# A change to a kernel

A Trainium2 kernel in raw Bass. Each change is traced through the code before it is run; then its result is given, and at the end why.

## The inputs

The reference program's inputs, by name, type and shape:

~~~text
x: float32 [6250, 64]
src: int32 [200000]
dst: int32 [200000]
edge_attr_32: float32 [200000, 32]
edge_type_4: int32 [200000]
L0_gnn_W: float32 [4, 64, 64]
L0_gnn_b: float32 [4, 64]
L0_gnn_w_ih: float32 [192, 64]
L0_gnn_w_hh: float32 [192, 64]
L0_gnn_b_ih: float32 [192]
L0_gnn_b_hh: float32 [192]
L1_gnn_W: float32 [64, 64]
L1_gnn_a: float32 [1, 128]
L3_gnn_u: float32 [16, 1]
L3_gnn_W1: float32 [97, 128]
L3_gnn_b1: float32 [128]
L3_gnn_W2: float32 [128, 64]
L3_gnn_b2: float32 [64]
~~~

## The kernel

This version passes the check below. Parts that the changes do not touch are left out, as marked.

~~~python
import concourse.bass as bass
from concourse import mybir
from contextlib import ExitStack
from itertools import count
from math import prod
F32 = mybir.dt.float32
BF16 = mybir.dt.bfloat16
F16 = mybir.dt.float16
I32 = mybir.dt.int32
ALU = mybir.AluOpType
ACT = mybir.ActivationFunctionType
AX = mybir.AxisListType
P = 128
N = 6250
NB = 49
NP = NB * P
D = 64
FA = 32
KT = 4
STEPS = 4
E = 200000
EC = 1568
# ... lines 23 to 28 left out
STR = 4
SW = 996
W = STR * SW
TW = 4096
NOREC = 255 * 512
QP = 120
GR = 25
HP = P // 2
ROWS = (GR + 1) * HP * QP
XB = GR * HP * QP
XN = 112
BT = 8
NBT = EC // BT
MW = NB + P
# ... lines 43 to 55 left out
        self.eng, self.sem, self.n, self.base = eng, sem, 0, 0
# ... lines 57 to 65 left out
def build(nc, x, src, dst, attr, etype, W0, b0, wih, whh, bih, bhh, W1g, a1, u3, W13, b13, W23, b23, out):
# ... lines 67 to 78 left out
    def sems(st, *names):
        made_here = [nc.alloc_semaphore(n) for n in names]
        st.held += made_here
        return made_here
    def dma_sems(*names):
        return [nc.alloc_semaphore(n) for n in names]
    made = count()
    def sb(st, name, shape, dt=F32):
        return st.enter_context(nc.sbuf_tensor(f"{name}_{next(made)}", shape, dt))
    ps_all = top.enter_context(nc.psum_tensor("ps_all", [P, 8 * 512], F32))
    def bank(b, n=1):
        return ps_all[:, b * 512:(b + n) * 512]
# ... lines 91 to 96 left out
    def later(i, at):
        return not isinstance(i, int) or i >= at
    with top:
        rec_d = nc.dram_tensor("rec_d", (P * W + DUM, 1), I32).ap()
        cnt_d = [nc.dram_tensor(f"cnt{k}_d", (ROWS, 512), F16).ap() for k in range(2)]
# ... lines 102 to 108 left out
        row_d = nc.dram_tensor("row_d", (RB * P * P,), BF16).ap()
# ... lines 110 to 124 left out
        dsT = dsP[0:1, 0:W].bitcast(I32)
        ioH = sb(early, "ioH", [P, 512], F16)
        idH = sb(early, "idH", [P, P], F16)
        with ExitStack() as rank:
# ... lines 129 to 137 left out
            identb = sb(rank, "identb", [P, P], BF16)
# ... lines 139 to 141 left out
            hist = sb(rank, "hist", [NB, NBT, MW], F16)
# ... lines 143 to 148 left out
            with Phase() as ph:
                (s_c, s_m, s_ld, s_df, s_def, s_v, s_z) = sems(
# ... lines 151 to 178 left out
                def _(sp):
                    sp.wait_ge(s_m, 3)
                    for tile, a in ((srcI, src), (dstI, dst), (etI, etype)):
                        sp.dma_start(tile[0:P - 1, :], a[0:(P - 1) * EC].rearrange("(p c) -> p c", c=EC)).then_inc(s_ld, 16)
                        sp.dma_start(tile[P - 1:P, 0:TAIL], a[(P - 1) * EC:E].rearrange("(p c) -> p c", p=1)).then_inc(s_ld, 16)
                    sp.wait_ge(s_df, 2)
                    sp.dma_start(rec_d[0:P * W, :].rearrange("(p w) a -> p (w a)", p=P), dflt[:, :]).then_inc(s_def, 16)
                    for half in range(2):
                        extra = cnt_d[half][XB:ROWS, :].rearrange("(p q) c -> p q c", q=QP)
                        for k in range(XN // 7):
                            sp.dma_start(extra[:, 7 * k:7 * k + 7, :],
                                         zc[0:HP, :].rearrange("p (q c) -> p q c", c=512)).then_inc(s_def, 16)
                    sp.wait_ge(s_def, 16 * (1 + 2 * (XN // 7)))
                @block.vector
                def _(dve):
# ... lines 194 to 197 left out
                    dve.tensor_copy(identb[:, :], ident[:, :])
                    dve.wait_ge(s_ld, 96)
# ... lines 200 to 210 left out
                    dve.scalar_tensor_tensor(trash[:, :], ioC[:, :], float(P * W), flag[:, :], ALU.add, ALU.mult)
                    link(dve.scalar_tensor_tensor(trash2[:, :], ioC[:, :], float(E), flag[:, :], ALU.add, ALU.mult))
            with Phase() as ph:
                s_mk = sems(ph, "b_marks0", "b_marks1")
# ... lines 215 to 220 stand in the diff
                zero = sb(ph, "zero", [P, 256])
                OH = dsP[0:NB, :]
                win = sb(ph, "win", [P, 32])
                six = sb(ph, "six", [P, 1])
                cnt = sb(ph, "cnt", [NB, NB])
                cntI = sb(ph, "cntI", [NB, NB], I32)
                nw = sb(ph, "nw", [NB, NB])
                h2 = sb(ph, "h2", [NB, P])
# ... lines 229 to 233 left out
                GT = sb(ph, "GT", [P, 35, 100])
# ... lines 235 to 241 left out
                    sb(ph, n, [P, 32]) for n in ("wsel", "nsel", "val", "jj", "j15", "sst", "q1", "same", "main", "last",
                                                 "xs", "xi", "f1", "f2", "blk"))
                sameH = sb(ph, "sameH", [P, 32], F16)
                (i1, i2, destI) = (sb(ph, n, [P, 32], I32) for n in ("i1", "i2", "destI"))
# ... lines 246 to 254 stand in the diff
                def _(pool):
                    pool.iota(ioW, [[1, TW]], base=0, channel_multiplier=0,
                              allow_small_or_imprecise_dtypes=True).then_inc(s_c, 1)
                    pool.iota(win[:, :], [[1, 32]], base=0, channel_multiplier=32,
# ... lines 259 to 262 left out
                def _(sp):
                    sp.wait_ge(s_rc, 4)
                    rows = row_d.rearrange("(b c p) -> c b p", c=P, p=P)
                    sp.dma_start(rows[:, 0:RB - 1, :], rowS[:, 0:RB - 1, :]).then_inc(s_rd, 16)
                    sp.dma_start(rows[0:EC - (RB - 1) * P, RB - 1, :], rowS[0:EC - (RB - 1) * P, RB - 1, :]).then_inc(s_rd, 16)
# ... lines 268 to 273 left out
                def _(dve):
                    link = Chain(dve, s_v)
                    link(dve.memset(zero[:, :], 0.0))
                    for h in range(2):
                        marks(dve, h, h * BT).then_inc(s_mk[h], 1)
                    with dve.Fori(1, NBT // 2) as i:
# ... lines 280 to 291 stand in the diff
                    dve.tensor_reduce(rs[:, 0:1], nw[:, :], AX.X, ALU.add)
                    dve.tensor_reduce(rs[:, 1:2], h2[:, :], AX.X, ALU.add).then_inc(s_ps, 1)
                    link(dve.tensor_tensor_scan(exs[:, :], nw[:, :], zero[0:NB, 0:NB], 0.0, ALU.add, ALU.add))
                    dve.tensor_tensor(exs[:, :], exs[:, :], nw[:, :], ALU.subtract)
                    link(dve.tensor_tensor_scan(st2[:, :], h2[:, :], zero[0:NB, 0:P], 0.0, ALU.add, ALU.add))
                    link(dve.tensor_tensor(st2[:, :], st2[:, :], h2[:, :], ALU.subtract))
# ... lines 298 to 306 left out
                    dve.tensor_scalar(base[:, NB:MW], st2[:, :], 1024.0, None, ALU.add).then_inc(s_G, 1)
# ... lines 308 to 351 left out
                    dve.tensor_reduce(tot[:, :], xs[:, :], AX.X, ALU.add).then_inc(s_tt, 1)
# ... lines 353 to 383 left out
                    dve.tensor_copy(st_src[:, :], bank(1)[:, 0:NB])
                    link(dve.tensor_copy(cn_src[:, :], bank(1)[:, 64:64 + NB]))
                @block.tensor
                def _(pe):
                    def counted(i, h):
                        pe.wait_ge(s_mk[h], i + 1)
                        if later(i, 1):
                            pe.wait_ge(s_kp[h], i)
                        for j in range(BT):
                            mm = pe.matmul(psC[h], S[h][:, j, :], M[h][:, j, :], start=j == 0, stop=j == BT - 1)
                        mm.then_inc(s_us[h], 1)
                    for b in range(RB):
                        n = min(P, EC - b * P)
# ... lines 397 to 407 stand in the diff
                    pe.wait_ge(s_G, 1)
                    pe.wait_ge(s_oh, 1)
                    ov = OH[:, :].rearrange("s (w c) -> s c w", c=32)
# ... lines 411 to 415 left out
                    pe.matmul(psH[:, 204:205], tri[:, :], tot[:, :], start=True, stop=True,
                              skip_group_check=True).then_inc(s_xo, 1)
                    pe.wait_ge(s_gt, 1)
                    pe.transpose(bank(1)[:, 0:NB], st2[:, :], ident[0:NB, 0:NB])
                    pe.transpose(bank(1)[:, 64:64 + NB], h2[:, :], ident[0:NB, 0:NB])
# ... lines 421 to 427 left out
                def _(act):
                    for k in range(4):
# ... lines 430 to 432 left out
                        act.activation(rowS[0:m, k * 4:k * 4 + n, :],
                                       bank(3 + k)[0:m, 0:n * P].rearrange("p (b e) -> p b e", e=P), ACT.Copy).then_inc(s_rc, 1)
                    with act.Fori(0, NBT // 2) as i:
                        for h in range(2):
                            act.wait_ge(s_us[h], i + 1)
                            act.sem_inc(s_tick, 1)
                            act.activation(hist[:, bass.ds(i * 2 + h, 1), :].rearrange("s a c -> s (a c)"), psC[h],
                                           ACT.Copy).then_inc(s_kp[h], 1)
                    act.wait_ge(s_bt, 1)
                    for b in range(7):
                        n = 2 if b == 6 else 5
                        cp = act.activation(GT[:, b * 5:b * 5 + n, :], psT[:, b, 0:n * 100].rearrange("p (c k) -> p c k", k=100),
                                            ACT.Copy)
                    cp.then_inc(s_gt, 1)
            with Phase() as ph:
                s_mk = sems(ph, *(f"c_marks{k}" for k in range(4)))
                s_pos = sems(ph, *(f"c_placed{k}" for k in range(4)))
                s_sc = dma_sems(*(f"c_scattered{k}" for k in range(4)))
                s_rk = sems(ph, *(f"c_rows{k}" for k in range(4)))
                (s_tick, s_v, s_b, s_sT, s_G, s_Gm, s_pa, s_pb, s_ha, s_hb, s_Q, s_prod) = sems(
# ... lines 453 to 474 left out
                def _(sp):
                    sp.dma_start(keys_d, srcF[:, :]).then_inc(s_kd, 16)
                    def rows(u, b):
# ... lines 478 to 483 left out
                    sp.dma_start(dsT[:, :].rearrange("a (i q u) -> a i q u", q=STR, u=4),
                                 dest_d[0:W].rearrange("(a q i u) -> a i q u", a=1, q=STR, u=4)).then_inc(s_tb, 16)
# ... lines 486 to 495 left out
                def column(j):
                    at = (j % 2) * MW
                    return psQ[j // 4][:, (j % 4) // 2, at:at + MW]
                @block.tensor
                def _(pe):
# ... lines 501 to 506 left out
                    def tallied(k, b, j):
                        return pe.matmul(psH[k][0:NB, :], S[b][:, j, :], M[b][:, j, :], start=False, stop=True,
                                         skip_group_check=True)
                    def looked(b, h, j):
                        pe.matmul(column(j), sT[b][:, j, :], (pre[j] if j else lohi[h])[:, :], start=True, stop=False,
                                  skip_group_check=True)
                        return pe.matmul(column(j), Gm[h][:, j, :], M[b][:, j, :], start=False, stop=True,
                                         skip_group_check=True)
# ... lines 515 to 581 left out
                def _(dve):
# ... lines 583 to 597 left out
                    def read(i, b, half):
                        h = b % 2
                        dve.wait_ge(s_Q, (i * 4 + b) * 2 + half + 1)
                        for j in range(half * 4, half * 4 + 4):
                            q = column(j)
                            to = pq[half][:, j % 4, :]
# ... lines 604 to 651 left out
                def _(pool):
                    pool.iota(ioH[:, :], [[1, 512]], base=0, channel_multiplier=0, allow_small_or_imprecise_dtypes=True)
                    with pool.Fori(0, NBT // 4) as i:
                        for c in range(2):
                            pool.wait_ge(s_pos[2 * c], i + 1)
                            pool.wait_ge(s_pos[2 * c + 1], i + 1)
                            pool.sem_inc(s_tick, 1)
                            for b in (2 * c, 2 * c + 1):
                                for j in range(BT):
                                    pool.indirect_dma_start(rec_d, bass.IndirectOffsetOnAxis(posS[b][:, j:j + 1], 0),
                                                            payS[b][:, j:j + 1], None).then_inc(s_sc[b], 16)
                    for b in range(4):
                        pool.wait_ge(s_sc[b], 16 * BT * (NBT // 4))
        with Phase() as ph:
            s_sd = sems(ph, "d_marks0", "d_marks1")
            s_mk = sems(ph, *(f"d_keys{q}" for q in range(STR)))
# ... lines 668 to 674 stand in the diff
            slT = [sb(ph, f"slT{h}", [P, STR, 4], F16) for h in range(2)]
            kkT = [sb(ph, f"kkT{h}", [P, STR, 4]) for h in range(2)]
            Sw = [sb(ph, f"Sw{h}", [P, STR, P], F16) for h in range(2)]
            Dw = [sb(ph, f"Dw{h}", [P, STR, P], F16) for h in range(2)]
            Kw = [[sb(ph, f"Kw{q}{h}", [P, 512], F16) for h in range(2)] for q in range(STR)]
            R = [[sb(ph, f"R{q}{u}", [P, 512], F16) for u in range(4)] for q in range(STR)]
            ps = [[bank(q * 2 + h) for h in range(2)] for q in range(STR)]
            block = ph.enter_context(nc.Block())
            IT = SW // 4
            recV = rec[:, :].rearrange("p (q w) -> p q w", q=STR)
            smV = smT[:, :].rearrange("p (q w) -> p q w", q=STR)
            @block.vector
            def _(dve):
                link = Chain(dve, s_v)
                for q in range(STR):
                    link(dve.memset(R[q][3][:, :], 0.0))
# ... lines 691 to 696 left out
                def marks(i, u, free, k=0):
                    h = u % 2
                    w = i * 4 + u
                    if free is not None:
                        for q in range(STR):
                            dve.wait_ge(s_mm[q], free)
                    dve.tensor_tensor(Sw[h][:, :, :], across(ioH[:, 0:P], STR),
                                      slT[k][:, :, u:u + 1].broadcast_to((P, STR, P)), ALU.is_equal).then_inc(s_sd[h], 1)
                    dve.tensor_tensor(Dw[h][:, :, :], across(idH[:, :], STR),
                                      smV[:, :, bass.ds(w, 1)].broadcast_to((P, STR, P)), ALU.mult).then_inc(s_sd[h], 1)
                    for q in range(STR):
# ... lines 708 to 713 left out
                dve.wait_ge(s_ld, 16)
                n0 = link.base + link.n
                with dve.Fori(1, IT) as i:
                    link.enter(i - 1, 2)
                    dve.wait_ge(s_sd[1], i * 4)
                    dve.wait_ge(s_mk[STR - 1], i * 4)
                    decoded(i, 0)
# ... lines 721 to 740 stand in the diff
                def turn(i, u):
                    h = u % 2
                    pe.wait_ge(s_sd[h], i * 4 + (u // 2 * 2 + 2))
                    for q in range(STR):
                        pe.wait_ge(s_mk[q], i * 4 + (u + 1))
                        if later(i, 1) or u >= 2:
                            pe.wait_ge(s_ev[q], i * 4 + (u - 1))
                        pe.matmul(ps[q][h], Sw[h][:, q, :], Kw[q][h][:, :], start=True, stop=False)
                    for q in range(STR):
                        if later(i, 1) or u >= 1:
                            pe.wait_ge(s_ev[q], i * 4 + u)
                        pe.matmul(ps[q][h], Dw[h][:, q, :], R[q][(u + 3) % 4][:, :], start=False,
                                  stop=True).then_inc(s_mm[q], 1)
                for u in range(4):
                    turn(0, u)
                with pe.Fori(1, IT) as i:
                    for u in range(4):
                        turn(i, u)
# ... lines 759 to 773 stand in the diff
                sp.dma_start(recV[:, :, 0:4], recs[:, :, 0:4]).then_inc(s_ld0, 16)
                sp.dma_start(recV[:, :, 4:SW], recs[:, :, 4:SW]).then_inc(s_ld, 16)
                stores(sp, mybir.EngineType.SP, 0, s_even)
                for k in range(4 * STR):
                    sp.wait_ge(s_even[k], 16 * IT)
                    sp.wait_ge(s_odd[k], 16 * IT)
            @block.gpsimd
            def _(pool):
                stores(pool, mybir.EngineType.Pool, 1, s_odd)
        early.close()
        X = sb(top, "X", [P, NB, D])
        def norm_tiles(st, tag):
            return [sb(st, tag + n, s) for n, s in (("t3", [P, NB, D]), ("m1", [P, NB]), ("v1", [P, NB]), ("sd", [P, NB]))]
        def norm_dve(dve, link, feat, tiles, s_var, s_dev):
            t3, m1, v1, sd = tiles
            link(dve.tensor_reduce(m1[:, :], X[:, :, :], AX.X, ALU.add))
# ... lines 790 to 807 left out
        class Scans:
            def __init__(self, st, lo, hi):
                self.lo, self.hi = lo, hi
                (self.s_us, self.s_pv) = sems(st, "k_used", "k_before")
                self.s_in = sems(st, "k_slab0", "k_slab1")
                self.s_wr = sems(st, "k_stored0", "k_stored1")
# ... lines 814 to 823 left out
            def pool_load(self, pool, i, k):
                pool.dma_start(self.slab[k][:, :, :], self.sv[:, bass.ds(i * SLAB, SLAB), :]).then_inc(self.s_in[k], 16)
# ... lines 826 to 842 left out
            def first(self, dve, link):
# ... lines 844 to 870 left out
        class Sorted:
# ... lines 872 to 891 left out
            def more(self, pool, n):
                rows, cols = [nc.values_load_multi_w_load_instructions(
                    exT[0:1, bass.ds(n + at, 1)], engines=(mybir.EngineType.Pool,), min_val=0,
                    max_val=(NB - 1) * P)[1][0] for at in (P, 2 * P)]
# ... lines 896 to 946 left out
        with l0:
            H3 = [sb(l0, f"H3{k}", [P, NB, 3 * D], BF16) for k in range(2)]
            AGH = sb(l0, "AGH", [P, NP])
# ... lines 950 to 954 left out
            with Phase() as ph:
# ... lines 956 to 969 left out
                def _(pool):
                    pool.memset(raw[:, :, :], 0.0).then_inc(s_z, 1)
                    pool.memset(BK[:, :, :], 0.0).then_inc(s_z, 1)
                    pool.memset(X[:, NB - 1, :], 0.0).then_inc(s_z, 1)
                    pool.memset(S[:, :, 0:D], 0.0).then_inc(s_z, 1)
                @block.sync
                def _(sp):
                    sp.wait_ge(s_z, 4)
                    sp.dma_start(X[:, 0:NB - 1, :], x[0:(NB - 1) * P, :].rearrange("(b p) f -> p b f", p=P)).then_inc(s_ld, 16)
                    sp.dma_start(X[0:N - (NB - 1) * P, NB - 1, :], x[(NB - 1) * P:N, :]).then_inc(s_ld, 16)
                    W0v = W0.rearrange("k h d -> (k h) d")
                    for dst_ap, src_ap in (
# ... lines 982 to 987 left out
                        sp.dma_start(dst_ap, src_ap).then_inc(s_ld, 16)
                    for t in range(4):
                        sp.dma_start(BK[32 * t:32 * t + 1, :, :],
                                     b0[t // 2 * 2:t // 2 * 2 + 2, :].rearrange("(a k) h -> a k h", a=1)).then_inc(s_ld, 16)
                @block.tensor
                def _(pe):
                    pe.wait_ge(s_ld, 16 * 16)
# ... lines 995 to 1010 left out
                def _(act):
                    norm_act(act, tiles, s_var, s_dev)
                    act.wait_ge(s_f, 1)
                    act.activation(H3[0][:, :, 0:D], feat, ACT.Copy).then_inc(s_p0, 1)
                    for i in range(NL):
                        act.wait_ge(s_tr, i + 1)
                        act.activation(AGH[:, i * LOT * P:(i + 1) * LOT * P].rearrange("p (k m) -> p k m", m=P),
                                       pst[i % 2][:, 0:LOT, :], ACT.Copy).then_inc(s_cp, 1)
                        if i == 2:
                            act.wait_ge(s_r1, 1)
                            act.activation(H3[0][:, :, D:2 * D], rest[:, :, :], ACT.Copy).then_inc(s_p1, 1)
                @block.vector
                def _(dve):
                    link = Chain(dve, s_v)
                    dve.memset(onesB[:, :], 1.0)
                    dve.wait_ge(s_ld, 16 * 16)
                    norm_dve(dve, link, feat, tiles, s_var, s_dev)
                    dve.sem_inc(s_f, 1)
                    dve.wait_ge(s_tp, 1)
                    dve.tensor_copy(Wg[:, :].rearrange("p (k m) -> p k m", k=2), psw[:, 0:2, :])
                    for u in range(2):
                        rows = slice(u * D, (u + 1) * D)
                        dve.tensor_copy(Wt[rows, :, :].rearrange("p k m -> p (k m)"), psw[rows, 2 + u, :])
# ... lines 1034 to 1036 left out
                    dve.sem_inc(s_r1, 1)
                    dve.wait_ge(s_p1, 1)
                    dve.tensor_tensor(H3[0][:, :, 2 * D:3 * D], rest[:, :, :], H3[0][:, :, D:2 * D], ALU.subtract)
            def gnn_step(st):
                first, final = st == 0, st == STEPS - 1
                lots = {0: (0, 17, None), 1: (17, 33, (0, 56)), 2: (33, 49, (56, XN))}.get(st)
                Hc, Hn = H3[st % 2], H3[(st + 1) % 2]
                with Phase() as ph:
                    t = f"f{st}_"
                    s_ld = sems(ph, *(t + f"load{b}" for b in range(4)))
                    s_us = sems(ph, *(t + f"used{b}" for b in range(4)))
                    (s_b, s_hx, s_xm, s_xa, s_xt, s_xd, s_ax, s_T, s_agg, s_gt, s_sig, s_tt, s_tan, s_h, s_tr, s_p0, s_r1,
                     s_p1, s_p2, s_hl, s_tick, s_v) = sems(ph, *(t + n for n in (
# ... lines 1050 to 1056 stand in the diff
                    tt, nn = (sb(ph, n, [P, 256]) for n in ("tt", "nn"))
                    r1 = sb(ph, "r1", [P, 2, D])
                    acc = [bank(0), bank(1)]
                    psA = bank(2)
                    psX = [bank(2), bank(6)]
                    psC = [bank(3), bank(4)]
                    psRZ, psN = bank(5), bank(6)
                    psTr = bank(7)[:, 0:256].rearrange("p (u m) -> p u m", u=2)
                    if first:
                        s_cs, s_bb, s_xs, s_bz = sems(ph, t + "summed", t + "bias", t + "xsummed", t + "cleared")
                        s_co = sems(ph, t + "sumout0", t + "sumout1")
                        s_xo = sems(ph, t + "xout0", t + "xout1")
                        s_bo = sems(ph, t + "biasout0", t + "biasout1")
# ... lines 1070 to 1075 left out
                    scans = Scans(ph, 0, NS) if final else None
                    rest_of = Sorted(ph, *lots) if lots else None
                    if st == 2:
                        (s_bd,) = sems(ph, t + "bounds")
                        bnd = sb(ph, "bnd", [P, P])
                        big = sb(ph, "big", [P, NB, P])
                        fin, re_, rs_ = (sb(ph, n, [P, NB]) for n in ("fin", "re", "rs"))
                    block = ph.enter_context(nc.Block())
# ... lines 1084 to 1090 stand in the diff
                        return nc.values_load_multi_w_load_instructions(
                            exT[0:1, at:at + n], engines=(kind,), min_val=0, max_val=most,
                            skip_runtime_bounds_check_because="the table is made on the chip from block numbers below NB")[1]
                    def staged(eng, kind, copy, y, held):
                        if y >= XN // 2:
                            return
# ... lines 1097 to 1107 stand in the diff
                        return k % 4, i * CH + k // 4
                    @block.sync
                    def _(sp):
                        if not first:
                            sp.dma_start(AGH[0:D, :], base_d).then_inc(s_b, 16)
                        def load(i, u, ch):
                            b, n = chunk(i, u, ch)
                            if not later(i, 1) and u * CH + ch < 4:
                                sp.wait_ge(s_xm, CH * (5 + ch))
                            else:
                                sp.wait_ge(s_us[b], n)
                            sp.sem_inc(s_tick, 1)
                            for half in range(2):
                                if isinstance(i, int) and i * BODY + u == LASTG:
                                    sp.dma_start(C[b][half:P:2, :, 0, :],
                                                 cv5[half][:, LASTG, ch * CH:(ch + 1) * CH, 0, :]).then_inc(s_ld[b], 16)
                                else:
                                    sp.dma_start(C[b][half:P:2, :, :, :].rearrange("p s d n -> p (s d n)").rearrange("p (a n) -> p a n", a=1),
                                                 cv[half][:, bass.ds(i * BODY + u, 1), ch * CH * 1024:(ch + 1) * CH * 1024]
                                                 ).then_inc(s_ld[b], 16)
                        def summed(i, u, ch):
                            k = u * CH + ch
                            sp.wait_ge(s_cs, i * (BODY * CH) + (k + 1))
                            sp.sem_inc(s_tick, 1)
                            w = P * (1 if isinstance(i, int) and i * BODY + u == LASTG else 2)
                            sp.dma_start(sumv[:, ch * CH:(ch + 1) * CH, bass.ds((i * BODY + u) * 256, w)],
                                         cs[k % 2][:, :, 0:w // P, :].rearrange("p s d n -> p s (d n)")).then_inc(s_co[k % 2], 16)
                        def biased(i, u):
                            sp.wait_ge(s_bb, i * BODY + (u + 1))
                            sp.sem_inc(s_tick, 1)
                            w = P * (1 if isinstance(i, int) and i * BODY + u == LASTG else 2)
                            sp.dma_start(base_d[:, bass.ds((i * BODY + u) * 256, w)], bb[u % 2][:, 0:w]).then_inc(s_bo[u % 2], 16)
# ... lines 1140 to 1151 left out
                        def extra(e):
                            if e >= 4:
                                sp.wait_ge(s_xm, CH * (e - 3))
                                sp.sem_inc(s_tick, 1)
                            for half in range(2):
                                sp.dma_start(C[e % 4][half:P:2, :, :, :].rearrange("p s d n -> p (s d n)"),
                                             xv[half][:, e * 2 * CH * 512:(e + 1) * 2 * CH * 512]).then_inc(s_ld[e % 4], 16)
                        def extra_out(y):
                            sp.wait_ge(s_xs, y + 1)
                            sp.sem_inc(s_tick, 1)
# ... lines 1162 to 1177 left out
                        if first:
# ... lines 1179 to 1181 left out
                            for k in range(2):
                                sp.wait_ge(s_co[k], 16 * ((GR * CH + 1 - k) // 2))
                                sp.wait_ge(s_xo[k], 16 * (XN // 4))
                                sp.wait_ge(s_bo[k], 16 * ((GR + 1 - k) // 2))
# ... lines 1186 to 1196 left out
                    def _(pe):
                        def counted(y):
                            k, e, j = y % 2, y // CH, y % CH
                            if j == 0:
                                pe.wait_ge(s_ld[e % 4], 32 * (e // 4 + 1))
                            pe.wait_ge(s_hx, y + 1)
                            if y >= 2:
                                pe.wait_ge(s_xa, y - 1)
                            c = C[e % 4][:, j, :, :]
                            for u in range(2):
# ... lines 1207 to 1213 stand in the diff
                                    for th in range(2):
                                        mm = pe.matmul(psC[k][th * D:th * D + 32, u * 256:(u + 1) * 256], onesB[:, :],
                                                       c[:, u, th * 256:(th + 1) * 256], start=True, stop=True)
                            mm.then_inc(s_xm, 1)
                        def xmsgs(y):
# ... lines 1219 to 1222 left out
                            for part, w, x in ((0, Wt, AXs[k]), (256, BK, CX[k] if first else None)):
                                for t in range(2 if x is not None else 0):
# ... lines 1225 to 1228 left out
                        counted(0)
# ... lines 1230 to 1233 left out
                        def main(i, u, ch):
# ... lines 1235 to 1239 left out
                            pe.wait_ge(s_ld[b], n * 32 + 96)
# ... lines 1241 to 1248 left out
                            for k in range(CH):
                                s = ch * CH + k
                                for m in range(3):
                                    for th in range(2):
                                        to = acc[u % 2][th * D:(th + 1) * D, 0:nu * 256]
# ... lines 1254 to 1257 left out
                        def msgs(i, u):
# ... lines 1259 to 1265 left out
                            for part, w, x in ((0, Wt, AXs[u % 2]), (256, BK, CX[u % 2] if first else None)):
                                for t in range(2 if x is not None else 0):
                                    to = psA[0:D, part:part + nu * P].rearrange("p (d n) -> p d n", d=nu)
# ... lines 1269 to 1271 left out
                        def gates(i, u):
# ... lines 1273 to 1278 left out
                            for k in range(4):
                                to = (psRZ if k < 2 else psN)[D:2 * D, (k % 2) * 256:(k % 2) * 256 + w]
# ... lines 1281 to 1302 left out
                        with pe.Fori(1, LASTG // BODY) as i:
                            for u in range(BODY):
                                slot(i, u, (i, u - 1) if u else (i - 1, BODY - 1))
                        slot(LASTG // BODY, 0, (LASTG // BODY - 1, BODY - 1))
                        msgs(LASTG // BODY, 0)
                        gates(LASTG // BODY, 0)
                        turned(LASTG // BODY, 0)
                    @block.scalar
                    def _(act):
                        sources = []
                        def copied(to, at):
# ... lines 1314 to 1320 stand in the diff
                            act.wait_ge(s_xm, y + 1)
                            if y >= 2:
                                act.wait_ge(s_xt, y - 1)
                            if first:
                                for u in range(2):
# ... lines 1326 to 1332 stand in the diff
                            nu = pairs(g)
                            w = nu * P
                            hi = slice(D, 2 * D)
                            b, n = chunk(i, u, CH - 1)
                            act.wait_ge(s_us[b], n + 1)
                            if later(g, 2):
                                act.wait_ge(s_T, g - 1)
                            if first:
                                act.activation(CX[u % 2][:, 0:nu * 256], psC[u % 2][:, 0:nu * 256], ACT.Copy)
                            act.activation(AXs[u % 2][:, 0:nu * 256], acc[u % 2][:, 0:nu * 256], ACT.Copy).then_inc(s_ax, 1)
                            h = AGH[hi, bass.ds(g * 256, w)]
                            if later(g, 2):
                                act.wait_ge(s_tr, g - 1)
                                act.sem_inc(s_tick, 1)
                            act.activation(GH[u % 2][hi, 0:w], h, ACT.Copy).then_inc(s_hl, 1)
# ... lines 1348 to 1353 left out
                            if not final:
                                act.wait_ge(s_h, g + 1)
                                act.sem_inc(s_tick, 1)
# ... lines 1357 to 1359 left out
                                act.activation(Hn[:, blocks, 0:D], psTr[:, 0:nu, D:2 * D], ACT.Copy).then_inc(s_p0, 1)
                                act.wait_ge(s_r1, g + 1)
                                act.activation(Hn[:, blocks, D:2 * D], r1[:, 0:nu, :], ACT.Copy).then_inc(s_p1, 1)
# ... lines 1363 to 1369 left out
                    def _(dve):
                        link = Chain(dve, s_v)
                        dests, sources = [], []
                        def extra(y):
                            k, e, j = y % 2, y // CH, y % CH
                            if first:
                                dve.wait_ge(s_ld[e % 4], 32 * (e // 4 + 1))
# ... lines 1377 to 1382 left out
                                dve.sem_inc(s_xs, 1)
                            if y % 8 == 0:
                                dests[:] = places(mybir.EngineType.DVE, 2 * y + 2 * P, 16, (NB - 1) * P)
                            to = dests[2 * (y % 8):2 * (y % 8) + 2]
                            dve.wait_ge(s_xt, y + 1)
                            for u in range(2):
                                at = AGH[0:D, bass.ds(to[u], P)]
                                if first:
                                    bt = BX[:, bass.ds(to[u], P)]
                                    dve.tensor_tensor(bt, psX[k][0:D, 256 + u * P:256 + (u + 1) * P], bt, ALU.add)
                                link(dve.tensor_tensor(at, psX[k][0:D, u * P:(u + 1) * P], at, ALU.add))
                            dve.sem_inc(s_xd, 1)
                        if first:
                            dve.memset(BX[:, :], 0.0)
                            for k in range(2):
# ... lines 1398 to 1409 stand in the diff
                            k = u * CH + ch
                            nu = pairs(i * BODY + u)
                            b, n = chunk(i, u, ch)
                            dve.wait_ge(s_ld[b], n * 32 + 96)
                            if not later(i, 1) and k < 2:
                                dve.wait_ge(s_xo[k], 16 * (XN // 4))
                            if later(i, 1) or k >= 2:
                                dve.wait_ge(s_co[k % 2], i * (16 * BODY * CH // 2) + 16 * (k // 2))
                            c = C[b][:, :, 0:nu, :].rearrange("p s d n -> p (s d) n") if nu == 2 else C[b][:, :, 0, :]
                            to = cs[k % 2][:, :, 0:nu, :].rearrange("p s d n -> p (s d) n") if nu == 2 else cs[k % 2][:, :, 0, :]
                            half = c2[:, :, 0:nu, :].rearrange("p s d n -> p (s d) n") if nu == 2 else c2[:, :, 0, :]
                            dve.tensor_tensor(to, c[:, :, 0:P], c[:, :, P:2 * P], ALU.add)
                            link(dve.tensor_tensor(half, c[:, :, 2 * P:3 * P], c[:, :, 3 * P:4 * P], ALU.add))
                            link(dve.tensor_tensor(to, to, half, ALU.add))
                            dve.sem_inc(s_cs, 1)
                        def agg(i, u):
                            g = i * BODY + u
                            w = pairs(g) * P
                            at = AGH[0:D, bass.ds(g * 256, w)]
                            dve.wait_ge(s_T, g + 1)
                            if first:
# ... lines 1431 to 1433 left out
                                dve.sem_inc(s_bb, 1)
# ... lines 1435 to 1437 left out
                            dve.tensor_tensor(GH[u % 2][0:D, 0:w], psA[0:D, 0:w], at, ALU.add).then_inc(s_agg, 1)
# ... lines 1439 to 1453 left out
                        def rest(i, u):
# ... lines 1455 to 1457 left out
                            if final:
                                dve.wait_ge(s_tr, g + 1)
                                dve.tensor_tensor(X[:, blocks, :], psTr[:, 0:nu, D:2 * D], X[:, blocks, :], ALU.add).then_inc(s_p2, 1)
# ... lines 1461 to 1481 left out
                        def located(u):
# ... lines 1483 to 1487 left out
                            at, t = ((fin, re_), (st_src, rs_))[u // 2]
# ... lines 1489 to 1527 left out
        with ExitStack() as late:
# ... lines 1529 to 1647 left out
            PC = [(j * 512, 512, 2) for j in range(6)] + [(6 * 512, P, 1)]
            accs = bank(0, 7).rearrange("p (b n) -> p b n", b=7)
            def accumulated(pe, lhsT, tile, first, lo=0, hi=7):
                for j in range(lo, min(hi, 7)):
                    at, n, k = PC[j]
# ... lines 1653 to 1656 left out
            def copied_out(act, O):
                for j, (at, n, k) in enumerate(PC):
                    cp = act.activation(O[0:k * D, at:at + n], accs[0:k * D, j, 0:n], ACT.Copy)
# ... lines 1660 to 1669 left out
            def nodes_out(dve, to, s_tn, s_on):
                for g in range(7):
# ... lines 1672 to 1674 left out
                    cp = dve.tensor_copy(to[:, g * 4:g * 4 + n, :], v[:, 0:n, 0:D])
                    if n == 4:
                        cp = dve.tensor_copy(to[:, 25 + g * 4:25 + g * 4 + n, :], v[:, 0:n, D:2 * D])
                    cp.then_inc(s_on, 1)
                dve.wait_ge(s_on, 7)
            with Phase() as ph:
                s_ld = sems(ph, *(f"n_load{k}" for k in range(4)))
# ... lines 1682 to 1695 left out
                O = C[1]
# ... lines 1697 to 1699 left out
                NU, MID = 14, 3072
                parts = (slice(0, MID), slice(MID, NP))
                def piece(k):
                    at = k // 2 * 896 + k % 2 * 384
                    return slice(at, at + (512 if k % 2 else 384))
                def parts3(k):
                    g, at = k // 5, piece(k // 5 * 5).start
# ... lines 1707 to 1709 left out
                def _(sp):
                    sp.dma_start(ad[:, :], dot_d.rearrange("(a n) -> a n", a=1).broadcast_to((P, NP))).then_inc(s_rd, 16)
                    for g in range(3):
                        at, to = piece(5 * g).start, piece(min(5 * g + 4, NU - 1)).stop
# ... lines 1714 to 1791 left out
                def _(pe):
# ... lines 1793 to 1796 left out
                    for s in range(NB + 1):
                        for k in range(NU):
                            if s < NB:
                                pe.wait_ge(s_r, s * NU + k + 1)
                                rows, cols = parts3(k)
                                pe.matmul(room[k % 2], ones3[rows, :], ad3[rows, cols], start=False, stop=True,
                                          skip_group_check=True).then_inc(s_u, 1)
# ... lines 1804 to 1814 left out
            with Phase() as ph:
                s_ld = sems(ph, "s_load0", "s_load1", "s_load2")
# ... lines 1817 to 1824 left out
                O = sb(ph, "O", [P, HALF])
# ... lines 1826 to 1970 left out
~~~

## The check

Each version is built for the chip and then run in the instruction-level simulator with its race detector on. The run must end, and the outputs must be finite and agree with the reference within bounds. A version can fail by a data race, a semaphore race, a deadlock, NaN or inf, wrong values, a read of memory that it has not written, or a refusal by the build. The simulator fills memory that was never written with NaN and refuses most reads of bytes that still belong to an earlier tile.

## Change 1, to the kernel above

~~~diff
--- before.py
+++ after.py
@@ -215,6 +215,7 @@
                 s_us = sems(ph, "b_used0", "b_used1")
                 s_kp = sems(ph, "b_kept0", "b_kept1")
                 (s_rt, s_rc, s_rd) = sems(ph, *("b_" + n for n in ("rowsturned", "rowscopied", "rowsout")))
+                (s_tick2, s_sum) = sems(ph, "b_tick2", "b_summed")
                 (s_tick, s_v, s_ps, s_st, s_G, s_oh, s_bt, s_gt, s_tt, s_xo, s_ex, s_xe, s_tab, s_wr, s_c) = sems(
                     ph, *("b_" + n for n in ("tick", "dve", "sums", "starts", "rows", "reached", "looked", "looksb",
                                              "totals", "offsets", "extras", "extrasps", "tables", "stored", "const")))
@@ -246,9 +247,9 @@
                 tot = sb(ph, "tot", [P, 1])
                 psH = bank(0)
                 psC = [bank(1 + h)[0:NB, 0:MW] for h in range(2)]
+                psS = bank(7)[:, 0:MW]
                 rowS = sb(ph, "rowS", [P, RB, P], BF16)
                 isHi = sb(ph, "isHi", [KB, 1])
-                total = sb(ph, "total", [NB, MW])
                 psT = bank(1, 7).rearrange("p (b n) -> p b n", b=7)
                 block = ph.enter_context(nc.Block())
                 @block.gpsimd
@@ -280,12 +281,10 @@
                         for h in range(2):
                             dve.wait_ge(s_us[h], i)
                             marks(dve, h, i * (2 * BT) + h * BT).then_inc(s_mk[h], 1)
-                    dve.wait_ge(s_kp[0], NBT // 2)
-                    dve.wait_ge(s_kp[1], NBT // 2)
                     dve.wait_ge(s_c, 3)
-                    link(dve.tensor_reduce(total[:, :], hist[:, :, :].rearrange("s u c -> s c u"), AX.X, ALU.add))
-                    link(dve.tensor_copy(cnt[:, :], total[:, 0:NB]))
-                    dve.tensor_copy(h2[:, :], total[:, NB:MW])
+                    dve.wait_ge(s_sum, 1)
+                    link(dve.tensor_copy(cnt[:, :], psS[0:NB, 0:NB]))
+                    dve.tensor_copy(h2[:, :], psS[0:NB, NB:MW])
                     link(dve.tensor_scalar(cntI[:, :], cnt[:, :], float(P - 1), None, ALU.add))
                     link(dve.tensor_scalar(cntI[:, :], cntI[:, :], 7, None, ALU.arith_shift_right))
                     link(dve.tensor_scalar(nw[:, :], cntI[:, :], 1.0, None, ALU.max))
@@ -397,11 +396,23 @@
                         mm = pe.transpose(bank(3 + b // 4)[0:n, b % 4 * P:(b % 4 + 1) * P], sF[:, b * P:b * P + n], ident[:, :])
                         if b % 4 == 3 or b == RB - 1:
                             mm.then_inc(s_rt, 1)
+                    def summed(i, h, first, final):
+                        pe.wait_ge(s_kp[h], i + 1)
+                        pe.sem_inc(s_tick2, 1)
+                        return pe.matmul(psS, identb[0:NB, :], hist[:, bass.ds(i * 2 + h, 1), :].rearrange("s a c -> s (a c)"),
+                                         start=first, stop=final, skip_group_check=True)
                     for h in range(2):
                         counted(0, h)
-                    with pe.Fori(1, NBT // 2) as i:
+                    for h in range(2):
+                        counted(1, h)
+                        summed(0, h, h == 0, False)
+                    with pe.Fori(2, NBT // 2) as i:
                         for h in range(2):
                             counted(i, h)
+                            summed(i - 1, h, False, False)
+                    for h in range(2):
+                        mm = summed(NBT // 2 - 1, h, False, h == 1)
+                    mm.then_inc(s_sum, 1)
                     pe.wait_ge(s_ps, 1)
                     pe.matmul(psH[0:NB, 200:202], tri[0:NB, 0:NB], rs[:, :], start=True, stop=True,
                               skip_group_check=True).then_inc(s_st, 1)
@@ -668,7 +679,7 @@
             s_mm = sems(ph, *(f"d_counted{q}" for q in range(STR)))
             s_ev = sems(ph, *(f"d_kept{q}" for q in range(STR)))
             s_even = sems(ph, *(f"d_even{k}" for k in range(4 * STR)))
-            s_odd = dma_sems(*(f"d_odd{k}" for k in range(4 * STR)))
+            s_odd = dma_sems(*(f"d_odd{k}" for k in range(4 * STR - 1))) + sems(ph, "d_odd_last")
             (s_tick, s_ld0, s_ld, s_v) = sems(ph, *("d_" + n for n in ("tick", "first", "load", "dve")))
             rec = sb(ph, "rec", [P, W], I32)
             tI = [sb(ph, f"tI{k}", [P, STR, 4], I32) for k in range(2)]
@@ -721,20 +732,31 @@
                     for u in range(4):
                         marks(i, u, i * 4 + (u - 1))
                 link.leave(n0, IT - 1)
+            OWN = STR * 4 - 1
+            def stored(eng, half, q, u, to, done):
+                eng.dma_start(cnt_d[half][bass.ds(to, HP, step=QP), :], R[q][u][half:P:2, :]).then_inc(done[q * 4 + u], 16)
             @block.scalar
             def _(act):
-                def turn(i, u):
-                    for q in range(STR):
-                        act.wait_ge(s_mm[q], i * 4 + (u + 1))
-                        if later(i, 1):
-                            act.wait_ge(s_even[q * 4 + u], i * 16)
-                            act.wait_ge(s_odd[q * 4 + u], i * 16)
-                        act.activation(R[q][u][:, :], ps[q][u % 2], ACT.Copy).then_inc(s_ev[q], 1)
-                for u in range(4):
-                    turn(0, u)
+                def turn(i):
+                    to = nc.values_load_multi_w_load_instructions(
+                        dsT[0:1, bass.ds(i * (4 * STR) + OWN, 1)], engines=(mybir.EngineType.Activation,), min_val=0,
+                        max_val=ROWS - 1 - (HP - 1) * QP,
+                        skip_runtime_bounds_check_because="the table of rows is made on the chip from counts, inside the tensor"
+                    )[1]
+                    for u in range(4):
+                        for q in range(STR):
+                            act.wait_ge(s_mm[q], i * 4 + (u + 1))
+                            if later(i, 1):
+                                act.wait_ge(s_even[q * 4 + u], i * 16)
+                                act.wait_ge(s_odd[q * 4 + u], i * 16)
+                            act.activation(R[q][u][:, :], ps[q][u % 2], ACT.Copy).then_inc(s_ev[q], 1)
+                    q, u = divmod(OWN, 4)
+                    act.wait_ge(s_ev[q], i * 4 + (u + 1))
+                    for half, done in ((0, s_even), (1, s_odd)):
+                        stored(act, half, q, u, to[0], done)
+                turn(0)
                 with act.Fori(1, IT) as i:
-                    for u in range(4):
-                        turn(i, u)
+                    turn(i)
             @block.tensor
             def _(pe):
                 pe.wait_ge(s_v, STR)
@@ -759,15 +781,15 @@
             def stores(eng, kind, half, done):
                 with eng.Fori(0, IT) as i:
                     to = nc.values_load_multi_w_load_instructions(
-                        dsT[0:1, bass.ds(i * (4 * STR), 4 * STR)], engines=(kind,), min_val=0,
+                        dsT[0:1, bass.ds(i * (4 * STR), OWN)], engines=(kind,), min_val=0,
                         max_val=ROWS - 1 - (HP - 1) * QP,
                         skip_runtime_bounds_check_because="the table of rows is made on the chip from counts, inside the tensor"
                     )[1]
                     for u in range(4):
                         for q in range(STR):
-                            eng.wait_ge(s_ev[q], i * 4 + (u + 1))
-                            eng.dma_start(cnt_d[half][bass.ds(to[q * 4 + u], HP, step=QP), :],
-                                          R[q][u][half:P:2, :]).then_inc(done[q * 4 + u], 16)
+                            if q * 4 + u < OWN:
+                                eng.wait_ge(s_ev[q], i * 4 + (u + 1))
+                                stored(eng, half, q, u, to[q * 4 + u], done)
             @block.sync
             def _(sp):
                 recs = rec_d[0:P * W, :].rearrange("(p q w) a -> p q (w a)", p=P, q=STR)
@@ -1050,7 +1072,8 @@
                          "base", "xfeat", "xcounted", "xsbuf", "xmsgs", "xadded", "sbuf", "msgs", "agg", "gates", "sigmoid",
                          "pretanh", "tanh", "feat", "turned", "part0", "rest", "part1", "part2", "staged", "tick", "dve")))
                     C = [sb(ph, f"C{b}", [P, CH, 2, 512], F16) for b in range(4)]
-                    HX = [sb(ph, f"HX{k}", [P, 2, 3 * D], BF16) for k in range(2)]
+                    BODY, LASTG, AHEAD = 4, GR - 1, 4
+                    HX = [sb(ph, f"HX{k}", [P, 2, 3 * D], BF16) for k in range(AHEAD)]
                     AXs = [sb(ph, f"AX{k}", [P, 512]) for k in range(2)]
                     GH = [sb(ph, f"GH{k}", [P, 256]) for k in range(2)]
                     RT = sb(ph, "RT", [P, 512])
@@ -1084,7 +1107,6 @@
                     cv = [c.rearrange("(g p q) n -> p g (q n)", p=HP, q=QP) for c in cnt_d]
                     cv5 = [c.rearrange("(g p s d) n -> p g s d n", p=HP, s=QP // 2, d=2) for c in cnt_d]
                     sumv = csum_d.rearrange("(s p) n -> p s n", p=P)
-                    BODY, LASTG = 4, GR - 1
                     def pairs(g):
                         return 1 if isinstance(g, int) and g == LASTG else 2
                     def places(kind, at, n, most):
@@ -1097,11 +1119,11 @@
                         if y % 8 == 0:
                             held[:] = places(kind, 2 * y, 16, (NB - 1) * 3 * D)
                         at = held[2 * (y % 8):2 * (y % 8) + 2]
-                        if y >= 2:
-                            eng.wait_ge(s_xm, y - 1)
+                        if y >= AHEAD:
+                            eng.wait_ge(s_xm, y - AHEAD + 1)
                             eng.sem_inc(s_tick, 1)
                         for u in range(2):
-                            cp = copy(HX[y % 2][:, u, :], Hc[:, :, :].rearrange("p b f -> p (b f)")[:, bass.ds(at[u], 3 * D)])
+                            cp = copy(HX[y % AHEAD][:, u, :], Hc[:, :, :].rearrange("p b f -> p (b f)")[:, bass.ds(at[u], 3 * D)])
                         cp.then_inc(s_hx, 1)
                     def chunk(i, u, ch):
                         k = u * CH + ch
@@ -1207,7 +1229,7 @@
                                 for m in range(3):
                                     for th in range(2):
                                         mm = pe.matmul(acc[k][th * D:(th + 1) * D, u * 256:(u + 1) * 256],
-                                                       HX[k][:, u, m * D:(m + 1) * D], c[:, u, th * 256:(th + 1) * 256],
+                                                       HX[y % AHEAD][:, u, m * D:(m + 1) * D], c[:, u, th * 256:(th + 1) * 256],
                                                        start=m == 0, stop=m == 2)
                             if first:
                                 for u in range(2):
@@ -1314,7 +1336,7 @@
                             return act.activation(to, at, ACT.Copy)
                         if first:
                             act.wait_ge(s_bz, 1)
-                            for y in range(2):
+                            for y in range(AHEAD):
                                 staged(act, mybir.EngineType.Activation, copied, y, sources)
                         for y in range(XN // 2):
                             k = y % 2
@@ -1326,7 +1348,7 @@
                                     act.activation(CX[k][u * D:u * D + 32, :], psC[k][u * D:u * D + 32, :], ACT.Copy)
                             act.activation(AXs[k][:, :], acc[k], ACT.Copy).then_inc(s_xa, 1)
                             if first:
-                                staged(act, mybir.EngineType.Activation, copied, y + 2, sources)
+                                staged(act, mybir.EngineType.Activation, copied, y + AHEAD, sources)
                         act.wait_ge(s_xt, XN // 2)
                         def post(i, u):
                             g = i * BODY + u
@@ -1398,12 +1420,12 @@
                                 link(dve.memset(CX[k][:, :], 0.0))
                             dve.sem_inc(s_bz, 1)
                         else:
-                            for y in range(2):
+                            for y in range(AHEAD):
                                 staged(dve, mybir.EngineType.DVE, dve.tensor_copy, y, sources)
                             dve.wait_ge(s_b, 16)
                         for y in range(XN // 2):
                             if not first:
-                                staged(dve, mybir.EngineType.DVE, dve.tensor_copy, y + 2, sources)
+                                staged(dve, mybir.EngineType.DVE, dve.tensor_copy, y + AHEAD, sources)
                             extra(y)
                         hi = slice(D, 2 * D)
                         def summed(i, u, ch):
~~~

### Trace

1. Diff in order.
 - Phase b gains `s_tick2` and `s_sum`.
 - `psS = bank(7)[:, 0:MW]` appears and SBUF `total` goes.
 - DVE loses two `s_kp` waits and a reduce over `hist`, and copies from `psS` instead.
 - PE gains `summed`.
 - Phase d: `s_odd[15]` comes from `sems`.
 - ACT takes over the stores of slot `OWN`; `stores` loads 15 values and skips that slot.
 - GNN step: `HX` goes from 2 to 4 buffers, with the indices and waits of `staged`, `counted` and the prologues.
 - `BODY, LASTG` move up.

2. Operands of `summed`. `identb[0:NB, :]` is [49,128] BF16 and the `hist` slice is [49,177] F16. The output is 128 by 177 fp32, 708 bytes, inside one 2 KiB bank. The mixed 16-bit pair also occurs in `HX` (BF16) against `C` (F16). `out[m,n]` is `hist[m,n]` for m < 49 and zero above, so `psS[0:NB]` is the right part. `identb` is written by `dve.tensor_copy(identb[:, :], ident[:, :])` in the preceding phase's block, before any phase b read. Each `hist` entry is a count of at most 8*128 = 1024, exact in F16, and totals stay under 2^24.

3. Does every `hist` row enter the sum once? NBT = 196, so NBT // 2 = 98.
 - First trips: `counted(0,0)`, `counted(0,1)`, `counted(1,0)`, `summed(0,0)` with start True, `counted(1,1)`, `summed(0,1)` without start.
 - Middle trip i = 50: rows 98 and 99.
 - Last trip i = 97: rows 192 and 193.
 - Epilogue: `summed(97, h)` gives rows 194 and 195.

 Rows 0 to 195 are each taken once.

4. Is `hist` written before PE reads it? ACT's activation into row 2i+h does `.then_inc(s_kp[h], 1)`, and `summed(i, h)` waits `s_kp[h] >= i + 1`. At i = 97 this is 98, the last increment. ACT needs `s_us[h] >= i+1`, raised by `counted(i,h)`, which precedes `summed(i,h)` on PE by one trip, or in the same program order in the epilogue. `counted(i,h)` itself needs `s_kp[h] >= i`, which ACT raises after `counted(i-1,h)`. No cycle appears.

5. Could another `first_mm` disturb the open sum in bank 7? The Trainium skill's PSUM page says a start clears the bits of the whole bank over the written quadrants. `counted` starts groups in banks 1 and 2. Row transposes use `bank(3 + b // 4)`; 1568 columns make 13 blocks, hence banks 3 to 6. ACT reads `bank(3 + k)`, k < 4. Bank 7 has no other printed user until `psT`. The only start in `psS` is i = 0, h = 0, so the sum survives.

6. PSUM collision in bank 7 on the DVE side. DVE waits `s_sum >= 1`, raised by the very last matmul, and matmuls complete in order. PE then waits `s_ps` and writes bank 0. The `psT` work follows `pe.wait_ge(s_G, 1)`, raised by DVE after both copies. That orders the bank both ways.

7. The removed DVE waits on `s_kp`: PE waited for both at 98 before raising `s_sum`, so the order is inherited. `cnt` is linked before `cntI`, as before; `h2` is followed by linked operations before its reduce. No printed reader of `total` remains. `s_tick2` is only incremented, by PE, and nobody printed waits on it.

8. Phase d, the index. `dsT` is laid out `(i q u)` with 4 and 4; element i*16+15 is q = 3, u = 3, matching `divmod(15, 4)`. The others load 0 to 14 and the guard `q * 4 + u < OWN` keeps `to[...]` within 15 entries. `dsT` was filled in phase c, so ACT's load reads written bytes.

9. ACT's store by hand. Trip 0: the sixteen activations run, (3,3) last, raising `s_ev[3]` to 4. ACT waits `s_ev[3] >= 4`, its own completion, then issues half 0 on `s_even[15]` and half 1 on `s_odd[15]`; each reaches 16. Trip 1: before rewriting `R[3][3]` it waits both at 16. Trip 248: both at 3968; SP's final wait of 16*249 = 3984 is met. The own-engine wait is needed because issue is not completion, and it is present. `R[3][3]` is F16 into an F16 tensor with no cast, legal from ACT, which is HWDGE.

10. Can ACT's wait on itself deadlock? The activations depend on `s_mm`, and PE on `s_ev` already raised by earlier turns. Stores by SP and Pool of trip i need only `s_ev`. ACT's wait delays turn i+1 by one activation; nothing needed for `s_ev[3] = 4(i+1)` lies behind it.

11. DRAM destinations. Formerly all writes to `cnt_d[0]` were on SP; now slot 15 comes from ACT, with no order between it and SP's stores in flight. If two windows shared a row, for instance a dump row for unused windows, this would be a write-write race. The DMA page says neither queue nor engine orders completions, so sharing one queue gave no hardware order before either. The lines building `dest_d` are left out, so this stays open as a risk.

12. `s_odd` is a list of 15 plus a list of 1, so the index k up to 15 is valid. The last is raised only by ACT's DMA now, and waited by ACT and SP, with one producer. All its increments are collected by SP's 3984 before the phase ends.

13. `HX` ring. `staged(y)` for y >= 4 waits `s_xm >= y - 3`, meaning extras 0 to y-4 are counted; `HX[y % 4]` was last read by y-4. At y = 4 this is 1; at y = 55 it is 52. PE reads `HX[y % AHEAD]` after `s_hx >= y + 1`, and stagings are issued in order.

14. Does staging further ahead deadlock? On DVE, `staged(y + 4)` before `extra(y)` waits `s_xm >= y + 1`; formerly `staged(y + 2)` waited (y+2)-1, the same value. On ACT, `s_xm >= y + 1` was already waited at the top of the trip. The table reload at y = 8 precedes its uses, and y >= 56 returns early.

15. Space: two further HX of 2*192*2 = 768 bytes add 1536 bytes per partition in a step. The growth is small and the total cannot be formed. `BODY` and `LASTG` are now defined before their uses.

16. Weighing: the accumulation, the ring and the semaphore counts all close on printed lines. The riskiest new access is ACT's store of `R[3][3]`; its SBUF side closes with `act.wait_ge(s_ev[q], i * 4 + (u + 1))` and the `s_even`/`s_odd` waits. Its DRAM side depends on unseen row numbers, and a data race there is the leading alternative. The forecast is a pass.

Verdict before the run: it passes the check (chance of passing: 77 in 100).

### Result

The version passed the check. It also gave the right result on a Trainium2 chip.

## Why change 1 passed

A near version deadlocked:

~~~text
DeadlockException: Deadlock detected!
simulate(): machine quiescent with 13 timeline(s) still parked — deadlock:
  The program has branches, so an instruction said to be still to come may never run.
  Core 0: ACT is stuck at I-2771 (TensorLoad, kernel.py:741): d_load (Sem212) is 16 and must be >= 48. Everything found on this core that adds to it has run; SP I-3092 (DMACopy, kernel.py:798) is the last in program order.
  Core 0: PE is stuck at I-2937 (Matmult, kernel.py:775): d_kept0 (Sem174) is 0 and must be >= 1. ACT I-2774 (Activation, kernel.py:752) would add 1, but comes 1 instruction after I-2771, where ACT is stuck; 7 more instructions would add to it.
[cut]
~~~

From that version to this one:

~~~diff
--- before.py
+++ after.py
@@ -755,5 +755,4 @@
                     for half, done in ((0, s_even), (1, s_odd)):
                         stored(act, half, q, u, to[0], done)
-                act.wait_ge(s_ld, 48)
                 turn(0)
                 with act.Fori(1, IT) as i:
~~~

The new access that could most easily break is ACT's own load of a row number, `dsT[0:1, bass.ds(i * (4 * STR) + OWN, 1)]`, which comes before the sixteen activations of `turn`. `dsT` is filled by SP in the earlier phase, with `.then_inc(s_tb, 16)`, so the load needs no count from this phase. The wait on `s_tb` is among the left-out lines. The store after it is held by `act.wait_ge(s_ev[q], i * 4 + (u + 1))`.

The near version differs only by `act.wait_ge(s_ld, 48)` before `turn(0)`. In the printed lines of this phase `s_ld` is raised once, by `sp.dma_start(recV[:, :, 4:SW], recs[:, :, 4:SW]).then_inc(s_ld, 16)`; the first part goes to `s_ld0`. The message agrees: `d_load` is 16, must be >= 48, and all that adds to it has run. ACT parks at the TensorLoad I-2771, so activation I-2774 never raises `d_kept0`, and PE parks at I-2937. The deciding rule, that a wait above the total of all increments never ends, comes from the code and the message. With that line gone, no printed wait of ACT in this block exceeds its producers: 3968 is wanted on the last trip, and 248 finished trips of 16 give 3968.

The trace in hindsight. The forecast was right. Steps 8 to 10 decided it for the block where the near version failed: the table comes from the earlier phase, every count is met, and ACT's wait on its own activation closes no cycle. Recounted: 98 pairs give rows 0 to 195; 16*249 is 3984; two more `HX` add 1536 bytes. 

Step 8 rested on the left-out wait for `s_tb`. Step 11 left the DRAM rows open because the lines building `dest_d` are not printed; the run raised no race between ACT's and SP's stores, and the chip run gave the right result, though neither proves an order between the queues. Step 15 formed no total; the build accepted the growth.

To carry over. When work moves to another engine with waits of its own, add up every increment each awaited semaphore can receive in that phase and compare it with the wait. Check too that the semaphore counts the producer of the bytes being read.
